# Conditional MLP with per-row expert columns, added to a residual

A Trainium2 kernel in raw Bass, and a series of changes to it. Each change is traced through the code, then its result is given.

The kernel processes the input in blocks of two batch rows: a first layer with GELU, then a second layer whose output columns are shared weights plus the columns of the expert that `index` picks for each row, added to the input. Operands are split into HI and LO parts and multiplied in three matmul terms. The first `PLAIN` blocks use direct products, and the later ones use sums of operand blocks that need fewer products. The sync and scalar queues load data, the tensor engine transposes and multiplies into the PSUM tensors `fc1_ps`, `acc_ps` and `tr_ps`, the scalar engine makes HI parts and GELU, and the vector and GPSIMD engines make LO parts, sums and residual additions. Every order between engines comes from explicit semaphores with counted waits.

## The inputs

The reference program's inputs, by name, type and shape:

~~~text
x: float32 [32, 256, 256]
itok_B_0_15: int32 [32]
L0_cond_fc1_w: float32 [1024, 256]
L0_cond_fc1_b: float32 [1024]
L0_cond_fc2_w: float32 [192, 1024]
L0_cond_fc2_b: float32 [192]
L0_cond_experts_w: float32 [16, 64, 1024]
L0_cond_experts_b: float32 [16, 64]
~~~

## The kernel

This version passes the check below. Parts that the changes do not touch are left out, as marked.

~~~python
from contextlib import ExitStack
import concourse.bass as bass
from concourse import mybir
FP32 = mybir.dt.float32
FP32R = mybir.dt.float32r
BF16 = mybir.dt.bfloat16
ALU = mybir.AluOpType
ACT = mybir.ActivationFunctionType
HI, LO = 0, 1
A, B = 0, 1
def cond_mlp_residual(nc, x, index, fc1_w, fc1_b, fc2_w, fc2_b, experts_w, experts_b, out):
    P = 128
    ROWS, SEQ, DIM = x.shape
    HID = fc1_w.shape[0]
    SHARED = fc2_w.shape[0]
    E, PART = experts_w.shape[0], experts_w.shape[1]
    OUT = SHARED + PART
    R = 2
    T = SEQ // P
    TILES = R * T
    TOK = TILES * P
    BLOCKS = ROWS // R
    D = DIM // P
    K = HID // P
    HALF = K // 2
    GROUPS = 2
    PLAIN = 2
    PAIRS = K // 2
    BANK = 512
    GELUS = 4
    SLOTS = 6
    WARM = 12
    W_A11, W_A12, W_A22, W_S1, W_S2, W_S3, W_S4, W_A21 = range(8)
    X_B11, X_B21, X_B22, X_T1, X_T2, X_T3, X_T4 = range(7)
    S_ORDER = (0, 1, 3, 2)
    BANK_A, BANK_B, BANK_C = (0, 1), 2, 3
    S = 32
    Q = P // S
    XJ = DIM // Q
    HJ = HID // Q
    PA = PART // S
    SA = SHARED // S
    M = TOK // S
    x_blocks = x.rearrange("(n b) (t p) d -> n p (b t) d", b=R, p=P)
    out_blocks = out.rearrange("(n b) (t p) d -> n p (b t) d", b=R, p=P)
    x_pieces = x.rearrange("(n b) (m r) (q j) -> n q r (b m) j", b=R, r=S, q=Q)
    w1_halves = fc1_w.rearrange("(q h p) d -> h p q d", q=Q, p=P)
    w1_pieces = fc1_w.rearrange("(m r) (q j) -> q r m j", r=S, q=Q)
    w2_v = fc2_w.rearrange("(a r) (q j) -> q r a j", r=S, q=Q)
    ctx = ExitStack()
    with ctx:
        def sbuf(name, shape, dtype=FP32):
            return ctx.enter_context(nc.sbuf_tensor(name, shape, dtype))
        def psum(name, shape):
            return ctx.enter_context(nc.psum_tensor(name, shape, FP32))
        def sem(name):
            return ctx.enter_context(nc.semaphore(name))
# ... lines 58 to 83 left out
        x_slot, e_slot = (2, 0), (1, 3)
        fc1_ps = psum("fc1_ps", [P, 4, BANK])
        acc_ps = psum("acc_ps", [P, 2, BANK])
        tr_ps = psum("tr_ps", [P, 2, BANK])
        xt_plain = [xt[:, n, 0:4, :, :].rearrange("p (d v) h t -> p d v (h t)", d=D)
                    for n in range(PLAIN)]
        xt0 = xt_plain[0]
        x0_loaded = [sem(f"x0_loaded{b}") for b in range(R)]
        x_loaded = [sem(f"x_loaded{n}") for n in range(2)]
        xp_loaded = [sem(f"xp_loaded{n}") for n in range(2)]
# ... lines 94 to 104 left out
        gelu_loaded = sem("gelu_loaded")
        x0_tr = sem("x0_tr")
        w1_tr = sem("w1_tr")
        b1_tr = sem("b1_tr")
# ... lines 109 to 117 left out
        tile_filled = sem("tile_filled")
        x0_hi = sem("x0_hi")
        x1_hi = sem("x1_hi")
        w1_hi = sem("w1_hi")
        s_hi = sem("s_hi")
        w2_hi = sem("w2_hi")
        e_hi = sem("e_hi")
        xb_hi = sem("xb_hi")
        xt_hi = sem("xt_hi")
        conv_gelu = sem("conv_gelu")
        s1_copied = sem("s1_copied")
        s5_copied = sem("s5_copied")
        b_copied = sem("b_copied")
        up_gelu = sem("up_gelu")
        c21_gelu = sem("c21_gelu")
        c22_gelu = sem("c22_gelu")
        h_hi = sem("h_hi")
        warm_ready = sem("warm_ready")
        b1_ready = sem("b1_ready")
        x0_lo = sem("x0_lo")
        x1_lo = sem("x1_lo")
        w1_lo = sem("w1_lo")
        s_sq = sem("s_sq")
        s_lo = sem("s_lo")
        plain_lo = sem("plain_lo")
        w2_sq = sem("w2_sq")
        w2_lo = sem("w2_lo")
        e_sq = sem("e_sq")
        e_lo = sem("e_lo")
        x_sq = sem("x_sq")
        t_added = sem("t_added")
        xb_lo = sem("xb_lo")
        c11_added = sem("c11_added")
        v_added = sem("v_added")
        c12_added = sem("c12_added")
        c22_added = sem("c22_added")
        drained = sem("drained")
# ... lines 155 to 158 left out
        def group(n, g):
            return GROUPS * (n - PLAIN) + g
        def pair_at(t, half):
            return PAIRS * PLAIN + 2 * t + half
        def wait_h_lo(engine, q):
            if PAIRS <= q < PAIRS + 2:
                engine.wait_ge(plain_lo, q - PAIRS + 1)
            else:
                engine.wait_ge(h_lo, q + 1 if q < PAIRS else q - 1)
        def chunk_of(q, j):
            return 2 * (q % PAIRS) + j
        def s_bank(s):
            return (S_ORDER.index(s) + 1) % 2
        def additions(b):
            return 2 - b
        def drained_at(n, b, t):
            if n == 0:
                return 2 + b
            per_tile = 1 if n == LAST and b == 1 else 2 * additions(b)
            return 3 + 12 * (n - 1) + 8 * b + per_tile * (t + 1)
        def fc2_end(n, b, r):
            if n == 0:
                return r + 1
            late = (2 if b == 0 else -1) if n == LAST and r >= 2 else 0
            return PAIRS + R * PAIRS * (n - 1) + PAIRS * b + r + late + 1
        def tile_at(n, b):
            return 1 if n == 0 else R * (n - 1) + b + 2
        def acc_bank(n, b, t):
            return fc1_ps[:, BANK_B + t, :] if n == LAST and b == 0 else acc_ps[:, t, :]
        def fc2_columns(b):
            return slice(b * PART, b * PART + OUT)
        def expert_columns(v, b):
            return w2t[:, v, :, b * OUT:b * OUT + PART]
        def both_columns(v, half):
            return w2t[:, v, half * HALF:(half + 1) * HALF, :]\
                .rearrange("p k (s c) -> p s k c", c=PART)[:, 0:1 + OUT // PART:OUT // PART]
        def both_rows(half):
            return tr_ps[:, half, :].rearrange("p (k b c) -> p b k c", k=HALF, b=R)
        LAST = BLOCKS - 1
        LAST_T = group(LAST, GROUPS - 1)
        def feature_chunk(rows, d):
            return rows.rearrange("p (c d) -> p d c", d=D)[:, d, :]
        def bank(i):
            return fc1_ps[:, i, :].rearrange("p (j t) -> p j t", j=2)
        def load_w1(queue, half):
            queue.dma_start(w1_in[:, half * HALF:(half + 1) * HALF, :], w1_halves[half])\
                .then_inc(w1_loaded[half], 16)
        def w1_ps(half, d):
            return acc_ps[:, d, :] if half == 0 else fc1_ps[:, 2 + d, :]
        def x0_row(v, b):
            return xt0[:, :, v, b * SEQ:(b + 1) * SEQ]
        def x0_bank(b):
            return tr_ps[:, b, :].rearrange("p (d t) -> p d t", d=D)
        block = ctx.enter_context(nc.Block())
        @block.sync
        def _(sp):
            def load_experts(n):
                par = n % 2
                numbers = [sp.value_load(index_sb[0:1, R * n + b:R * n + b + 1],
                                         min_val=0, max_val=E - 1) for b in range(R)]
                dst = pieces[:, e_slot[par], :].rearrange("p (a j) -> p a j", j=HJ)
                for b, e in enumerate(numbers):
                    rows = experts_w[bass.ds(e, 1), :, :].rearrange(
                        "o (a r) (q j) -> q r (o a) j", r=S, q=Q)
                    for q in range(Q):
                        sp.dma_start(dst[S * q:S * (q + 1), PA * b:PA * (b + 1), :], rows[q])\
                            .then_inc(e_loaded[par], 16)
                return numbers
            def load_expert_bias(n, numbers):
                par = n % 2
                for b, e in enumerate(numbers):
                    sp.dma_start(e_bias[:, par, b, :],
                                 experts_b[bass.ds(e, 1), :].to_broadcast([P, PART]))\
                        .then_inc(be_loaded[par], 16)
            def load_x(n):
                sp.dma_start(resid[:, n % 2, :, :], x_blocks[n]).then_inc(x_loaded[n % 2], 16)
            def load_x_pieces(n):
                dst = pieces[:, x_slot[n % 2], :].rearrange("p (m j) -> p m j", m=M)
                for q in range(Q):
                    sp.dma_start(dst[S * q:S * (q + 1), :, :], x_pieces[n][q])\
                        .then_inc(xp_loaded[n % 2], 16)
            def store(n, b):
                sp.wait_ge(drained, drained_at(n, b, T - 1))
                ts = slice(b * T, (b + 1) * T)
                sp.dma_start(out_blocks[n][:, ts, :], resid[:, n % 2, ts, :])\
                    .then_inc(stored[n % 2], 16)
            def load_w1_pieces():
                for q in range(Q):
                    sp.dma_start(w1_piece[S * q:S * (q + 1), :, :, :]
                                 .rearrange("p q k j -> p (q k) j"), w1_pieces[q])\
                        .then_inc(w1p_loaded, 16)
            def load_x0(b):
                ts = slice(b * T, (b + 1) * T)
                sp.dma_start(resid[:, 0, ts, :], x_blocks[0][:, ts, :]).then_inc(x0_loaded[b], 16)
            load_x0(0)
            sp.wait_ge(x0_loaded[0], 16)
            load_x0(1)
            load_w1(sp, 1)
            for q in range(Q):
                sp.dma_start(w2_piece[S * q:S * (q + 1), :, :], w2_v[q]).then_inc(w2_loaded, 16)
            sp.wait_ge(index_loaded, 16)
            numbers = load_experts(0)
            load_x_pieces(1)
            load_expert_bias(0, numbers)
            load_x_pieces(2)
            numbers = load_experts(1)
            load_w1_pieces()
            sp.dma_start(bias[:, :], fc2_b.rearrange("(o n) -> o n", o=1).to_broadcast([P, SHARED]))\
                .then_inc(b2_loaded, 16)
            load_expert_bias(1, numbers)
            load_x(1)
            sp.wait_ge(x_sq, D)
            load_x_pieces(3)
            sp.wait_ge(e_sq, R)
            numbers = load_experts(2)
            sp.wait_ge(x_sq, 2 * D)
            load_x_pieces(4)
            sp.wait_ge(resid_ready, 4)
            load_expert_bias(2, numbers)
            store(0, 0)
            for n in range(PLAIN, BLOCKS):
                if n + 3 <= LAST:
                    sp.wait_ge(x_sq, D * (n + 1))
                    load_x_pieces(n + 3)
                store(n - 2, 1)
                sp.wait_ge(stored[n % 2], 16 * R * (n // 2))
                load_x(n)
                if n + 1 <= LAST:
                    sp.wait_ge(e_sq, R * n)
                    numbers = load_experts(n + 1)
                    sp.wait_ge(resid_ready, 4 * n)
                    load_expert_bias(n + 1, numbers)
                store(n - 1, 0)
            store(LAST - 1, 1)
            store(LAST, 0)
            for t in range(T):
                sp.wait_ge(drained, drained_at(LAST, 1, t))
                sp.dma_start(out_blocks[LAST][:, T + t, :], resid[:, LAST % 2, T + t, :])\
                    .then_inc(stored[LAST % 2], 16)
            for par in range(2):
                sp.wait_ge(stored[par], 16 * (R * (BLOCKS // 2) + (par == LAST % 2)))
        @block.gpsimd
        def _(pool):
            def residual(n, b):
                par = n % 2
                if n == 0:
                    pool.wait_ge(x0_loaded[b], 16)
                    pool.wait_ge(x0_tr, R)
                else:
                    pool.wait_ge(x_loaded[par], 16 * ((n + 1) // 2))
                pool.wait_ge(b2_loaded, 16)
                pool.wait_ge(be_loaded[par], 16 * R * (n // 2 + 1))
                rows = resid[:, par, b * T:(b + 1) * T, :]
                nc.gpsimd.tensor_tensor(
                    rows[:, :, 0:SHARED], rows[:, :, 0:SHARED],
                    bias[:, :].unsqueeze(1).to_broadcast([P, T, SHARED]),
                    ALU.add).then_inc(resid_ready, 1)
                nc.gpsimd.tensor_tensor(
                    rows[:, :, SHARED:OUT], rows[:, :, SHARED:OUT],
                    e_bias[:, par, b, :].unsqueeze(1).to_broadcast([P, T, PART]),
                    ALU.add).then_inc(resid_ready, 1)
            def pair_lo(q):
                slot = q % SLOTS
                pool.wait_ge(h_hi, q + 1)
                nc.gpsimd.tensor_tensor(
                    ht[:, slot, LO, :, :].rearrange("p k t -> p (k t)"),
                    gelu[:, q % GELUS, :, :].rearrange("p k t -> p (k t)"),
                    ht[:, slot, HI, :, :].rearrange("p k t -> p (k t)").bitcast(FP32),
                    ALU.subtract).then_inc(h_lo, 1)
            def x_sums_lo(n):
                pool.wait_ge(xt_hi, n - 1)
                nc.gpsimd.tensor_tensor(
                    xt[:, n % 2, X_T1:X_T4 + 1, LO, :], t_sum,
                    xt[:, n % 2, X_T1:X_T4 + 1, HI, :].bitcast(FP32),
                    ALU.subtract).then_inc(xt_lo, 1)
            def weight_rows(part, d):
                rows = w1_piece.rearrange("p q (h l i) (c d) -> p l d (q h) i c", h=2, l=2, d=D)
                return rows[:, part, d]
            def made(s):
                return s_in[:, s].rearrange("p q (h i) c -> p (q h) i c", h=2)
            def weight_sum(s, in0, in1, op):
                nc.gpsimd.tensor_tensor(made(s), in0, in1, op).then_inc(s_added, 1)
            nc.gpsimd.memset(ident[:, :], 0.0).then_inc(ident_zeroed, 1)
            pool.wait_ge(ident_zeroed, 1)
            nc.gpsimd.affine_select(out=ident[:, :], in_=ident[:, :], compare_op=ALU.not_equal,
                                    fill=1.0, base=0, pattern=[[-1, P]], channel_multiplier=1)\
# ... lines 345 to 347 left out
            x_sums_lo(PLAIN)
            pool.wait_ge(w1p_loaded, 16 * Q)
            pool.wait_ge(w1_tr, 2 * D)
            weight_sum(0, weight_rows(1, 0), weight_rows(1, 1), ALU.add)
            pool.wait_ge(s_added, 1)
            weight_sum(1, made(0), weight_rows(0, 0), ALU.subtract)
            pool.wait_ge(s_added, 2)
            weight_sum(3, weight_rows(0, 1), made(1), ALU.subtract)
            weight_sum(2, weight_rows(0, 0), weight_rows(1, 0), ALU.subtract)
# ... lines 357 to 359 left out
                pair_lo(PAIRS + r)
            for b in range(R):
                residual(1, b)
            for n in range(PLAIN, BLOCKS):
                for g in range(GROUPS):
                    t = group(n, g)
                    if t > 0:
                        pair_lo(pair_at(t - 1, 0))
                        pair_lo(pair_at(t - 1, 1))
                    if g == 0 and n + 1 <= LAST:
                        x_sums_lo(n + 1)
                    if g == 1:
                        for b in range(R):
                            residual(n, b)
            pair_lo(pair_at(LAST_T, 0))
            pair_lo(pair_at(LAST_T, 1))
        @block.scalar
        def _(act):
            def x0_high(b):
                act.wait_ge(x0_tr, b + 1)
                nc.scalar.activation(x0_row(HI, b), x0_bank(b), ACT.Copy).then_inc(x0_hi, 1)
            def w1_slots(half, d, v):
                cols = slice(2 * half * P, (2 * half + 2) * P)
                if d == 0:
                    return w1t[:, W_A11:W_A21 + 1:W_A21 - W_A11, v, cols]
                return w1t[:, W_A12:W_A22 + 1, v, cols]
            def w1_high(half, d):
                act.wait_ge(w1_tr, D * half + d + 1)
                src = w1_ps(half, d).rearrange("p (l c) -> p l c", l=2)
                nc.scalar.activation(w1_slots(half, d, HI), src, ACT.Copy).then_inc(w1_hi, 1)
            def s_high(s):
                act.wait_ge(s_sq, S_ORDER.index(s) + 1)
                nc.scalar.activation(w1t[:, W_S1 + s, HI, :],
                                     tr_ps[:, s_bank(s), :], ACT.Copy)\
                    .then_inc(s_hi, 1)
            def w2_high(f):
                act.wait_ge(w2_sq, f + 1)
                nc.scalar.activation(
                    w2t[:, HI, 2 * f:2 * f + 2, PART:OUT],
                    acc_ps[:, f % 2, 0:2 * SHARED].rearrange("p (k c) -> p k c", k=2),
                    ACT.Copy).then_inc(w2_hi, 1)
            def experts_high(n, b):
                act.wait_ge(e_sq, R * n + b + 1)
                if n >= 1:
                    act.wait_ge(fc2_done, fc2_end(n - 1, b, PAIRS - 1))
                nc.scalar.activation(expert_columns(HI, b),
                                     tr_ps[:, b, :].rearrange("p (k c) -> p k c", k=K),
                                     ACT.Copy).then_inc(e_hi, 1)
            def both_experts_high(n, half):
                act.wait_ge(e_sq, 2 * n + half + 1)
                if n == 1:
                    act.wait_ge(fc2_done, 2 * (half + 1))
                nc.scalar.activation(both_columns(HI, half), both_rows(half), ACT.Copy)\
                    .then_inc(e_hi, 1)
            def x_free(n):
                if n < 2 * PLAIN:
                    act.wait_ge(conv_filled, K * (n - 1))
                else:
                    act.wait_ge(p4_filled, group(n - 2, 1) + 1)
            def x1_high(d):
                act.wait_ge(x_sq, d + 1)
                nc.scalar.activation(xt_plain[1][:, d, HI, :], tr_ps[:, d, :], ACT.Copy)\
                    .then_inc(x1_hi, 1)
            def x_high(n):
                x_free(n)
                act.wait_ge(x_sq, D * (n - 1) + 1)
                nc.scalar.activation(xt[:, n % 2, X_B11, HI, :], tr_ps[:, 0, 0:SEQ], ACT.Copy)\
                    .then_inc(xb_hi, 1)
                act.wait_ge(x_sq, D * (n - 1) + 2)
                nc.scalar.activation(xt[:, n % 2, X_B21:X_B22 + 1, HI, :],
                                     tr_ps[:, 1, :].rearrange("p (h t) -> p h t", h=2), ACT.Copy)\
                    .then_inc(xb_hi, 1)
            def b_copy(n):
                act.wait_ge(x_sq, D * (n - 1) + 1)
                if n > PLAIN:
                    act.wait_ge(t_added, 4 * (n - PLAIN) - 2)
                    act.wait_ge(xb_lo, 2 * (n - PLAIN) - 1)
                nc.scalar.activation(b_rows[:, :], tr_ps[:, 0, :], ACT.Copy).then_inc(b_copied, 1)
            def s1_copy(t):
                act.wait_ge(p1_filled, t + 1)
                if t >= 1:
                    act.wait_ge(c11_added, t)
                else:
                    act.wait_ge(s_added, 4)
                nc.scalar.activation(s1, bank(BANK_A[t % 2]), ACT.Copy).then_inc(s1_copied, 1)
            def s5_copy(t):
                act.wait_ge(p5_filled, t + 1)
                if t >= 1:
                    act.wait_ge(c22_added, t)
                nc.scalar.activation(s5, bank(BANK_B), ACT.Copy).then_inc(s5_copied, 1)
            def x_sums_high(n):
                act.wait_ge(t_added, 4 * (n - 1))
                nc.scalar.activation(xt[:, n % 2, X_T1:X_T4 + 1, HI, :], t_sum, ACT.Copy)\
                    .then_inc(xt_hi, 1)
            def gelu_free(q):
                if q >= GELUS:
                    wait_h_lo(act, q - GELUS)
            def pair_high(q):
                if q >= SLOTS:
                    n, r = divmod(q - SLOTS, PAIRS)
                    act.wait_ge(fc2_done, fc2_end(n, R - 1, r))
                nc.scalar.activation(
                    ht[:, q % SLOTS, HI, :, :].rearrange("p k t -> p (k t)"),
                    gelu[:, q % GELUS, :, :].rearrange("p k t -> p (k t)"), ACT.Copy)\
                    .then_inc(h_hi, 1)
            def conv_chunk(c):
                q, j = c // 2, c % 2
                act.wait_ge(conv_filled, c + 1)
                if j == 0:
                    gelu_free(q)
                k = chunk_of(q, j)
                nc.scalar.activation(gelu[:, q % GELUS, j, :], fc1_ps[:, c % 4, :],
                                     ACT.Gelu, bias=b1[:, k:k + 1]).then_inc(conv_gelu, 1)
            def conv_high(q):
                act.wait_ge(conv_gelu, 2 * q + 2)
                pair_high(q)
# ... lines 476 to 485 left out
            def lower_pair(t):
# ... lines 487 to 494 left out
                for j in range(2):
                    k = 4 * (t % 2) + 2 + j
                    nc.scalar.activation(gelu[:, q % GELUS, j, 0:SEQ],
                                         fc1_ps[:, BANK_A[t % 2], j * SEQ:(j + 1) * SEQ],
                                         ACT.Gelu, bias=b1[:, k:k + 1]).then_inc(c21_gelu, 1)
                act.wait_ge(c22_gelu, 2 * t + 2)
                act.wait_ge(c21_gelu, 2 * t + 2)
                pair_high(q)
            act.dma_start(index_sb[:, :], index.rearrange("(o n) -> o n", o=1))\
                .then_inc(index_loaded, 16)
            load_w1(act, 0)
            act.dma_start(b1_in[:, :].rearrange("k (q c) -> k q c", q=Q),
                          fc1_b.rearrange("(q k c) -> k q c", q=Q, c=S))\
                .then_inc(b1_loaded, 16)
            act.wait_ge(ident_ready, 1)
            nc.scalar.activation(gelu[:, 0, 0, 0:1], ident[:, 0:1], ACT.Gelu)\
                .then_inc(gelu_loaded, 1)
            act.wait_ge(gelu_loaded, 1)
            x0_high(0)
            for d in range(D):
                w1_high(0, d)
            x0_high(1)
            for d in range(D):
                w1_high(1, d)
            act.wait_ge(b1_ready, 1)
            conv_chunk(0)
            conv_chunk(1)
            w2_high(0)
            w2_high(1)
            conv_chunk(2)
            w2_high(2)
            conv_chunk(3)
            w2_high(3)
            conv_high(0)
            conv_chunk(4)
            for half in range(2):
                both_experts_high(0, half)
            conv_chunk(5)
            conv_high(1)
            conv_chunk(6)
            for d in range(D):
                x1_high(d)
            conv_chunk(7)
            conv_high(2)
            b_copy(PLAIN)
# ... lines 540 to 588 left out
        def _(dve):
            def x0_low(b):
                dve.wait_ge(x0_hi, b + 1)
                nc.vector.tensor_tensor(x0_row(LO, b), x0_bank(b), x0_row(HI, b).bitcast(FP32),
                                        ALU.subtract).then_inc(x0_lo, 1)
            def w1_slots(half, d, v):
                cols = slice(2 * half * P, (2 * half + 2) * P)
                if d == 0:
                    return w1t[:, W_A11:W_A21 + 1:W_A21 - W_A11, v, cols]
                return w1t[:, W_A12:W_A22 + 1, v, cols]
            def w1_low(half, d):
                dve.wait_ge(w1_hi, D * half + d + 1)
                src = w1_ps(half, d).rearrange("p (l c) -> p l c", l=2)
                nc.vector.tensor_tensor(w1_slots(half, d, LO), src,
                                        w1_slots(half, d, HI).bitcast(FP32), ALU.subtract)\
                    .then_inc(w1_lo, 1)
            def s_square(s):
                dve.wait_ge(s_added, S_ORDER.index(s) + 1)
                nc.vector.transpose(
                    tr_ps[:, s_bank(s), :].rearrange("p (i q c) -> p i q c", i=HALF, c=S),
                    s_in[:, s].rearrange("p q i c -> p i q c")).then_inc(s_sq, 1)
            def s_low(s):
                dve.wait_ge(s_hi, S_ORDER.index(s) + 1)
                nc.vector.tensor_tensor(w1t[:, W_S1 + s, LO, :], tr_ps[:, s_bank(s), :],
                                        w1t[:, W_S1 + s, HI, :].bitcast(FP32), ALU.subtract)\
                    .then_inc(s_lo, 1)
# ... lines 615 to 625 left out
            def w2_low(f):
                dve.wait_ge(w2_hi, f + 1)
                k = 2 * f
                nc.vector.tensor_tensor(
                    w2t[:, LO, k:k + 2, PART:OUT],
                    acc_ps[:, f % 2, 0:2 * SHARED].rearrange("p (k c) -> p k c", k=2),
                    w2t[:, HI, k:k + 2, PART:OUT].bitcast(FP32), ALU.subtract)\
                    .then_inc(w2_lo, 1)
# ... lines 634 to 642 left out
            def experts_low(n, b):
                dve.wait_ge(e_hi, R * n + b + 1)
                nc.vector.tensor_tensor(expert_columns(LO, b),
                                        tr_ps[:, b, :].rearrange("p (k c) -> p k c", k=K),
                                        expert_columns(HI, b).bitcast(FP32), ALU.subtract)\
                    .then_inc(e_lo, 1)
# ... lines 649 to 657 left out
            def both_experts_low(n, half):
                dve.wait_ge(e_hi, 2 * n + half + 1)
                nc.vector.tensor_tensor(both_columns(LO, half), both_rows(half),
                                        both_columns(HI, half).bitcast(FP32), ALU.subtract)\
                    .then_inc(e_lo, 1)
            def x_square(n, d):
                par = n % 2
                if d == 0:
                    dve.wait_ge(xp_loaded[par], 16 * Q * ((n + 1) // 2))
                src = pieces[:, x_slot[par], :].rearrange("p (m c d) -> p d m c", m=M, d=D)
                nc.vector.transpose(tr_ps[:, d, :].rearrange("p (m c) -> p m c", c=S),
                                    src[:, d, :, :]).then_inc(x_sq, 1)
            def x_sum(o, in0, in1):
                nc.vector.tensor_tensor(t_sum[:, o, :], in0, in1, ALU.subtract)\
                    .then_inc(t_added, 1)
            def plain_low(q):
                dve.wait_ge(h_hi, q + 1)
                nc.vector.tensor_tensor(
                    ht[:, q % SLOTS, LO, :, :].rearrange("p k t -> p (k t)"),
                    gelu[:, q % GELUS, :, :].rearrange("p k t -> p (k t)"),
                    ht[:, q % SLOTS, HI, :, :].rearrange("p k t -> p (k t)").bitcast(FP32),
                    ALU.subtract).then_inc(plain_lo, 1)
            def x1_low(d):
                dve.wait_ge(x1_hi, d + 1)
                nc.vector.tensor_tensor(xt_plain[1][:, d, LO, :], tr_ps[:, d, :],
                                        xt_plain[1][:, d, HI, :].bitcast(FP32), ALU.subtract)\
                    .then_inc(x1_lo, 1)
            def x_sums_first(n):
                if n > PLAIN:
                    dve.wait_ge(xt_lo, n - PLAIN)
                dve.wait_ge(b_copied, n - 1)
                x_sum(0, b_rows[:, SEQ:2 * SEQ], b_rows[:, 0:SEQ])
                dve.wait_ge(xb_hi, 2 * (n - 1))
                x_sum(2, tr_ps[:, 1, SEQ:2 * SEQ], b_rows[:, SEQ:2 * SEQ])
            def x_sums_last(n):
                dve.wait_ge(t_added, 4 * (n - PLAIN) + 1)
                x_sum(1, tr_ps[:, 1, SEQ:2 * SEQ], t_sum[:, 0, :])
                dve.wait_ge(t_added, 4 * (n - PLAIN) + 3)
                x_sum(3, tr_ps[:, 1, 0:SEQ], t_sum[:, 1, :])
# ... lines 697 to 709 left out
            def add_c11(t):
                dve.wait_ge(s1_copied, t + 1)
                dve.wait_ge(p2_filled, t + 1)
                if t >= 1:
                    dve.wait_ge(up_gelu, 2 * t)
                nc.vector.tensor_tensor(upper[:, :, 0:SEQ], bank(BANK_C), s1, ALU.add)\
                    .then_inc(c11_added, 1)
            def add_v(t):
                dve.wait_ge(p6_filled, t + 1)
                dve.wait_ge(s5_copied, t + 1)
                if t >= 1:
                    dve.wait_ge(c12_added, t)
                nc.vector.tensor_tensor(v_sum, bank(BANK_A[t % 2]), s5, ALU.add)\
                    .then_inc(v_added, 1)
            def add_c12(t):
                dve.wait_ge(p3_filled, t + 1)
                dve.wait_ge(v_added, t + 1)
                nc.vector.tensor_tensor(upper[:, :, SEQ:2 * SEQ], bank(BANK_C), v_sum,
                                        ALU.add).then_inc(c12_added, 1)
            def add_c22(t):
                dve.wait_ge(p7_filled, t + 1)
                if t >= 1:
                    dve.wait_ge(c22_gelu, 2 * t)
                nc.vector.tensor_tensor(c22, bank(BANK_A[t % 2]), s5, ALU.add)\
                    .then_inc(c22_added, 1)
            def drain_first(b):
# ... lines 736 to 747 left out
                else:
                    nc.vector.tensor_tensor(dst, src, dst, ALU.add).then_inc(drained, 1)
            def drain_last():
                dve.wait_ge(resid_ready, 4 * LAST + 4)
# ... lines 752 to 759 left out
            def drain(n, b):
                dve.wait_ge(resid_ready, 4 * n + 2 * b + 2)
                for t in range(T):
# ... lines 763 to 767 left out
                    for v in (HI, LO):
# ... lines 769 to 778 left out
                        else:
                            nc.vector.tensor_tensor(dst, src, dst, ALU.add).then_inc(drained, 1)
            nc.vector.memset(warm_in[:, :], 0.0).then_inc(warm_ready, 1)
            x0_low(0)
            for d in range(D):
                w1_low(0, d)
            dve.wait_ge(b1_tr, 1)
            nc.vector.tensor_copy(b1[:, :], fc1_ps[:, 3, 0:K]).then_inc(b1_ready, 1)
            x0_low(1)
            for d in range(D):
# ... lines 789 to 875 left out
                    dve.wait_ge(e_lo, R * n + 1)
                    for d in range(D):
                        x_square(n + 2, d)
                add_c22(t)
            drain(LAST - 1, 1)
            experts_square(LAST, 1)
            experts_low(LAST, 1)
            drain(LAST, 0)
            drain_last()
        @block.tensor
        def _(pe):
            def transposes(dst, tiles):
                for c, tile in enumerate(tiles):
                    last = nc.tensor.transpose(dst[:, c * P:(c + 1) * P], tile, ident[:, :])
                return last
            def warm(times):
                bits = warm_in[:, :].bitcast(BF16)
                for _ in range(times):
                    nc.tensor.matmul(fc1_ps[:, 2, 0:2 * P], bits[:, 0:P], bits,
                                     start=True, stop=True)
            def x0_banks(b):
                pe.wait_ge(x0_loaded[b], 16)
                transposes(tr_ps[:, b, :], [feature_chunk(resid[:, 0, b * T + t, :], d)
                                            for d in range(D) for t in range(T)]).then_inc(x0_tr, 1)
            def w1_bank(half, d):
                dst = w1_ps(half, d).rearrange("p (k q c) -> p q k c", q=Q, c=S)
                for q in range(Q):
                    last = nc.tensor.transpose(
                        dst[:, q], feature_chunk(w1_in[:, half * HALF + q, :], d), ident[:, :])
                return last
            def conv_operand(j, d, v):
                m = 2 * (j // 4) + j % 2
                slot = ((W_A11, W_A12), (W_A21, W_A22))[j // 2 % 2][d]
                return w1t[:, slot, v, m * P:(m + 1) * P]
            def conv_chunk(c):
                k = chunk_of(c // 2, c % 2)
                if 2 <= c < 4:
                    pe.wait_ge(w1_lo, c + 1)
                if c >= 4:
                    pe.wait_ge(conv_gelu, c - 3)
                terms = [(d, w, v) for d in range(D) for w, v in ((HI, HI), (HI, LO), (LO, HI))]
                for at, (d, w, v) in enumerate(terms):
                    last = nc.tensor.matmul(fc1_ps[:, c % 4, :], conv_operand(k, d, w),
                                            xt_plain[c // K][:, d, v, :],
                                            start=(at == 0), stop=(at == len(terms) - 1))
                last.then_inc(conv_filled, 1)
            def first(c, b, d, w, v):
                return nc.tensor.matmul(fc1_ps[:, c, b * SEQ:(b + 1) * SEQ], conv_operand(c, d, w),
                                        xt0[:, d, v, b * SEQ:(b + 1) * SEQ],
                                        start=(b == 0 and d == 0 and w == v), stop=True,
                                        skip_group_check=True)
            def product(n, g, dst, w, o, fresh):
                for j in range(2):
                    ms = slice((2 * g + j) * P, (2 * g + j + 1) * P)
                    for at, (wv, xv) in enumerate(((HI, HI), (HI, LO), (LO, HI))):
                        last = nc.tensor.matmul(
                            fc1_ps[:, dst, j * SEQ:(j + 1) * SEQ], w1t[:, w, wv, ms],
                            xt[:, n % 2, o, xv, :], start=(fresh and j == 0 and at == 0),
                            stop=True, skip_group_check=True)
                return last
            def product4(t):
                n, g = t // 2 + PLAIN, t % 2
                pe.wait_ge(c22_added, t + 1)
                product(n, g, BANK_A[t % 2], W_A22, X_T4, False).then_inc(p4_filled, 1)
            def fc2_first(r, first, count):
                for u in range(first, first + count):
# ... lines 942 to 952 left out
                    for at, (v, w) in enumerate(((HI, HI), (HI, LO), (LO, HI))):
                        last = nc.tensor.matmul(
                            dst, ht[:, r, v, j, ts], w2t[:, w, k, fc2_columns(b)],
                            start=(r == 0 and u % (2 * T) == 0 and at == 0), stop=True,
                            skip_group_check=True)
                    if u == 7:
                        last.then_inc(fc2_done, 1)
                    elif r == PAIRS - 1 and u == 3:
                        last.then_inc(tile_filled, 1)
            def fc2(n, b, r):
                q = PAIRS * n + r
# ... lines 964 to 968 left out
                for u in range(2 * T):
# ... lines 970 to 979 left out
                    acc = acc_bank(n, b, t)
                    nc.tensor.matmul(acc.rearrange("p (v o) -> p v o", v=2),
                                     ht[:, q % SLOTS, HI, j, ts], w2t[:, :, k, fc2_columns(b)],
                                     start=(k == 0), stop=True, skip_group_check=True)
                    last = nc.tensor.matmul(acc[:, OUT:2 * OUT],
                                            ht[:, q % SLOTS, LO, j, ts],
                                            w2t[:, HI, k, fc2_columns(b)],
                                            start=False, stop=True, skip_group_check=True)
                    if u == 3:
                        last.then_inc(fc2_done, 1)
                    elif r == PAIRS - 1 and u == 2:
                        last.then_inc(tile_filled, 1)
            def fc2_last(t, r):
                q = PAIRS * LAST + r
                wait_h_lo(pe, q)
                if r == 0:
                    pe.wait_ge(e_lo, R * LAST + 2)
                    pe.wait_ge(drained, drained_at(LAST - 1, 1, t))
                ts = slice((T + t) * P, (T + t + 1) * P)
                for j in range(2):
                    k = chunk_of(q, j)
                    for v, w in ((HI, HI), (HI, LO), (LO, HI)):
                        last = nc.tensor.matmul(acc_ps[:, t, 0:OUT], ht[:, q % SLOTS, v, j, ts],
                                                w2t[:, w, k, fc2_columns(1)],
                                                start=(k == 0 and v == HI and w == HI), stop=True,
                                                skip_group_check=True)
                if t == T - 1 and r != 2:
                    last.then_inc(fc2_done, 1)
                elif r == PAIRS - 1:
                    last.then_inc(tile_filled, 1)
            pe.wait_ge(warm_ready, 1)
            warm(WARM)
            pe.wait_ge(ident_ready, 1)
            x0_banks(0)
            pe.wait_ge(w1_loaded[0], 16)
            for d in range(D):
                w1_bank(0, d).then_inc(w1_tr, 1)
            x0_banks(1)
            pe.wait_ge(b1_loaded, 16)
            nc.tensor.transpose(fc1_ps[:, 3, 0:K], b1_in[:, :], ident[0:K, 0:K]).then_inc(b1_tr, 1)
            pe.wait_ge(x0_hi, 1)
            for d in range(D):
                pe.wait_ge(w1_hi, d + 1)
                for c in range(2):
                    first(c, 0, d, HI, HI)
                pe.wait_ge(x0_lo, 1)
                for c in range(2):
                    first(c, 0, d, HI, LO)
            for d in range(D):
                pe.wait_ge(w1_lo, d + 1)
                for c in range(2):
                    first(c, 0, d, LO, HI)
            pe.wait_ge(w1_loaded[1], 16)
            pe.wait_ge(b1_ready, 1)
            for d in range(D):
                w1_bank(1, d).then_inc(w1_tr, 1)
            pe.wait_ge(x0_hi, 2)
            for c in range(2):
                for w, v in ((HI, HI), (LO, HI), (HI, LO)):
                    if v == LO:
                        pe.wait_ge(x0_lo, 2)
                    for d in range(D):
                        last = first(c, 1, d, w, v)
                last.then_inc(conv_filled, 1)
            conv_chunk(2)
            conv_chunk(3)
# ... lines 1046 to 1057 left out
            for n in range(PLAIN, BLOCKS):
                for g in range(GROUPS):
# ... lines 1060 to 1067 left out
                    else:
                        pe.wait_ge(conv_gelu, PLAIN * K - 3 + t)
                    product(n, g, a, W_A11, X_B11, True).then_inc(p1_filled, 1)
                    if t == 0:
                        fc2(n - 1, g, 0)
                    if t > 0:
                        pe.wait_ge(c12_added, t)
                    else:
                        pe.wait_ge(conv_gelu, PLAIN * K)
                    product(n, g, BANK_C, W_A12, X_B21, True).then_inc(p2_filled, 1)
                    if g == 0:
                        pe.wait_ge(xt_lo, n - 1)
                    if t > 0:
                        pe.wait_ge(s5_copied, t)
                    else:
                        pe.wait_ge(s_lo, 1)
                    product(n, g, BANK_B, W_S1, X_T1, True).then_inc(p5_filled, 1)
                    if t > 0:
                        fc2(n - 1, g, 0)
# ... lines 1087 to 1092 left out
                    if t == 0:
                        pe.wait_ge(s_lo, 3)
                    product(n, g, BANK_C, W_S4, X_B22, True).then_inc(p3_filled, 1)
                    fc2(n - 1, g, 2)
                    pe.wait_ge(v_added, t + 1)
# ... lines 1098 to 1114 left out
_INS = ["x", "itok_B_0_15", "L0_cond_fc1_w", "L0_cond_fc1_b", "L0_cond_fc2_w", "L0_cond_fc2_b",
        "L0_cond_experts_w", "L0_cond_experts_b"]
def kernel(**inputs):
# ... lines 1118 to 1122 left out
    for name in _INS:
        a = np.ascontiguousarray(inputs[name])
        arrays[f"in_{name}"] = a
        args.append(nc.dram_tensor(f"in_{name}", a.shape, mybir.dt.from_np(a.dtype),
                                   kind="ExternalInput").ap())
    out = nc.dram_tensor("out", arrays["in_x"].shape, FP32, kind="ExternalOutput").ap()
# ... lines 1129 to 1132 left out
~~~

## The check

Each version is built for the chip and then run in the instruction-level simulator with its race detector on. The run must end, and the outputs must be finite and agree with the reference within bounds. A version can fail by a data race (a PSUM bank conflict among them), a semaphore race, a deadlock, NaN or inf, wrong values, a read of memory that it has not written, or a refusal by the build. The simulator fills memory that was never written with NaN and refuses most reads of bytes that still belong to an earlier tile.

## Change 1, to the kernel above

~~~diff
--- before.py
+++ after.py
@@ -29,7 +29,7 @@
     BANK = 512
     GELUS = 4
     SLOTS = 6
-    WARM = 12
+    WARM, FILL = 12, 4
     W_A11, W_A12, W_A22, W_S1, W_S2, W_S3, W_S4, W_A21 = range(8)
     X_B11, X_B21, X_B22, X_T1, X_T2, X_T3, X_T4 = range(7)
     S_ORDER = (0, 1, 3, 2)
@@ -133,6 +133,7 @@
         c22_gelu = sem("c22_gelu")
         h_hi = sem("h_hi")
         warm_ready = sem("warm_ready")
+        warmed = sem("warmed")
         b1_ready = sem("b1_ready")
         x0_lo = sem("x0_lo")
         x1_lo = sem("x1_lo")
@@ -251,7 +252,7 @@
                 ts = slice(b * T, (b + 1) * T)
                 sp.dma_start(resid[:, 0, ts, :], x_blocks[0][:, ts, :]).then_inc(x0_loaded[b], 16)
             load_x0(0)
-            sp.wait_ge(x0_loaded[0], 16)
+            sp.wait_ge(x0_loaded[0], 2)
             load_x0(1)
             load_w1(sp, 1)
             for q in range(Q):
@@ -891,8 +892,9 @@
             def warm(times):
                 bits = warm_in[:, :].bitcast(BF16)
                 for _ in range(times):
-                    nc.tensor.matmul(fc1_ps[:, 2, 0:2 * P], bits[:, 0:P], bits,
-                                     start=True, stop=True)
+                    last = nc.tensor.matmul(fc1_ps[:, 2, 0:2 * P], bits[:, 0:P], bits,
+                                            start=True, stop=True)
+                return last
             def x0_banks(b):
                 pe.wait_ge(x0_loaded[b], 16)
                 transposes(tr_ps[:, b, :], [feature_chunk(resid[:, 0, b * T + t, :], d)
@@ -1008,9 +1010,11 @@
                 elif r == PAIRS - 1:
                     last.then_inc(tile_filled, 1)
             pe.wait_ge(warm_ready, 1)
-            warm(WARM)
+            warm(WARM - 3).then_inc(warmed, 1)
+            warm(3)
             pe.wait_ge(ident_ready, 1)
             x0_banks(0)
+            warm(FILL)
             pe.wait_ge(w1_loaded[0], 16)
             for d in range(D):
                 w1_bank(0, d).then_inc(w1_tr, 1)
~~~

The change lowers the sync queue's wait on `x0_loaded[0]` before `load_x0(1)` from 16 to 2, adds a `warmed` increment inside the warm-up matmuls, and issues `warm(FILL)` after `x0_banks(0)`. Two things are to be checked: whether `fc1_ps` bank 2 holds nothing still needed when `warm(FILL)` writes it, and whether a wait for 2 on `x0_loaded[0]` is a sound point in that DMA's completion count.

`warm` writes zero products into `fc1_ps[:, 2, 0:2 * P]`, 256 columns of bank 2. The four `warm(FILL)` matmuls stand between `x0_banks(0)`, which writes `tr_ps`, and `w1_bank(0, d)`, which writes `acc_ps`. Bank 2 is next filled by `w1_bank(1, 0)` on the same engine, whose matmuls complete in program order, and `w1_high(1, 0)` reads it only behind `w1_tr` at 3. Nothing live is overwritten.

`load_x0(0)` is one DMA over 128 partitions with `.then_inc(x0_loaded[b], 16)`. The Trainium skill, page "DMA: Bandwidth & Descriptors", says that the 16 counts up to 16 engines that finish independently, so only the full count means that all data has landed. At `sp.wait_ge(x0_loaded[0], 2)` fourteen of the sixteen increments may be missing: the wait can pass inside the DMA it names, and the race detector refuses that.

On a chip no data would be harmed. `load_x0(1)` fills other tiles of `resid`, and `x0_banks(0)` and `residual` still wait for 16.

Verdict: it fails with a semaphore race.

Result: the version failed with a semaphore race.

~~~text
SemaphoreRace: SP (I-54) waits for semaphore $100 x0_loaded0 >= 2, which can be met part-way through SP (I-52) (incremented it to 16): on hardware the wait may pass before all of it has landed.
~~~

## Change 2, to the kernel above

~~~diff
--- before.py
+++ after.py
@@ -303,7 +303,7 @@
                 par = n % 2
                 if n == 0:
                     pool.wait_ge(x0_loaded[b], 16)
-                    pool.wait_ge(x0_tr, R)
+                    pool.wait_ge(x0_tr, D)
                 else:
                     pool.wait_ge(x_loaded[par], 16 * ((n + 1) // 2))
                 pool.wait_ge(b2_loaded, 16)
@@ -375,9 +375,10 @@
             pair_lo(pair_at(LAST_T, 1))
         @block.scalar
         def _(act):
-            def x0_high(b):
-                act.wait_ge(x0_tr, b + 1)
-                nc.scalar.activation(x0_row(HI, b), x0_bank(b), ACT.Copy).then_inc(x0_hi, 1)
+            def x0_high(d):
+                act.wait_ge(x0_tr, d + 1)
+                nc.scalar.activation(xt0[:, d, HI, :], tr_ps[:, d, :], ACT.Copy)\
+                    .then_inc(x0_hi, 1)
             def w1_slots(half, d, v):
                 cols = slice(2 * half * P, (2 * half + 2) * P)
                 if d == 0:
~~~

The change makes `x0_high` take `d`, copying `tr_ps[:, d, :]` into `xt0[:, d, HI, :]`, and has `residual` wait for `x0_tr` to reach `D`. Two things are to be checked: whether the bank layout that `x0_banks` writes is the one `x0_high` reads, and whether everything `x0_low(b)` reads through `x0_row(HI, b)` is written once `x0_hi` reaches `b + 1`.

`x0_banks(b)` fills `tr_ps[:, b, :]` in the order `for d in range(D) for t in range(T)`, so bank `b` holds one batch row with all its feature chunks. `xt_plain` splits four slots into `(d v)` with `v` HI or LO, so `D` is 2 and a bank holds 256 tokens of `d = 0`, then 256 of `d = 1`. The new `x0_high(0)` copies bank 0 into `xt0[:, 0, HI, :]`, which puts row 0's second chunk into row 1's columns. The layouts disagree, a fault in the values. The count in `residual` is unchanged, since `R` is also 2.

`x0_low(0)` waits only for `x0_hi` at 1 and reads `x0_row(HI, 0)`, which is `xt0[:, :, HI, 0:SEQ]` for both `d`. At that count only `d = 0` is written. `x0_high(1)` writes `d = 1`, behind two `w1_high(0, d)` calls and `x0_tr` at 2, while `x0_low(0)` directly follows the vector engine's memset. Half of what it reads from `xt` was never written. This is met before the misplaced values reach any output.

Verdict: it reads memory that it has not written, or goes out of bounds.

Result: the version read memory that it had not written, or went out of bounds.

~~~text
RuntimeError: Attempt to read data for sbuf tensor xt (id: 8) accessed memory that's partially uninitialized
~~~

## Change 3, to the kernel above

~~~diff
--- before.py
+++ after.py
@@ -29,7 +29,7 @@
     BANK = 512
     GELUS = 4
     SLOTS = 6
-    WARM = 12
+    WARM, FILL = 12, 4
     W_A11, W_A12, W_A22, W_S1, W_S2, W_S3, W_S4, W_A21 = range(8)
     X_B11, X_B21, X_B22, X_T1, X_T2, X_T3, X_T4 = range(7)
     S_ORDER = (0, 1, 3, 2)
@@ -133,6 +133,7 @@
         c22_gelu = sem("c22_gelu")
         h_hi = sem("h_hi")
         warm_ready = sem("warm_ready")
+        warmed = sem("warmed")
         b1_ready = sem("b1_ready")
         x0_lo = sem("x0_lo")
         x1_lo = sem("x1_lo")
@@ -251,7 +252,7 @@
                 ts = slice(b * T, (b + 1) * T)
                 sp.dma_start(resid[:, 0, ts, :], x_blocks[0][:, ts, :]).then_inc(x0_loaded[b], 16)
             load_x0(0)
-            sp.wait_ge(x0_loaded[0], 16)
+            sp.wait_ge(warmed, 1)
             load_x0(1)
             load_w1(sp, 1)
             for q in range(Q):
@@ -891,8 +892,9 @@
             def warm(times):
                 bits = warm_in[:, :].bitcast(BF16)
                 for _ in range(times):
-                    nc.tensor.matmul(fc1_ps[:, 2, 0:2 * P], bits[:, 0:P], bits,
-                                     start=True, stop=True)
+                    last = nc.tensor.matmul(fc1_ps[:, 2, 0:2 * P], bits[:, 0:P], bits,
+                                            start=True, stop=True)
+                return last
             def x0_banks(b):
                 pe.wait_ge(x0_loaded[b], 16)
                 transposes(tr_ps[:, b, :], [feature_chunk(resid[:, 0, b * T + t, :], d)
@@ -1008,9 +1010,11 @@
                 elif r == PAIRS - 1:
                     last.then_inc(tile_filled, 1)
             pe.wait_ge(warm_ready, 1)
-            warm(WARM)
+            warm(WARM - 3).then_inc(warmed, 1)
+            warm(3)
             pe.wait_ge(ident_ready, 1)
             x0_banks(0)
+            warm(FILL)
             pe.wait_ge(w1_loaded[0], 16)
             for d in range(D):
                 w1_bank(0, d).then_inc(w1_tr, 1)
~~~

The change starts `load_x0(1)` on a new semaphore `warmed`, incremented by the ninth warm-up matmul, instead of on `x0_loaded[0]`, and adds `warm(FILL)` after `x0_banks(0)`. Two things are to be checked: whether `warmed` is reached without anything the sync queue issues after its wait, and whether `fc1_ps` bank 2 holds no live data when `warm(FILL)` writes it.

`warm(WARM - 3).then_inc(warmed, 1)` puts the increment on the ninth warm-up matmul. Ahead of it the tensor engine has no wait but `pe.wait_ge(warm_ready, 1)`, which the vector engine's memset of `warm_in` raises without a wait of its own. Neither needs a transfer from the sync queue, so `sp.wait_ge(warmed, 1)` is met. `load_x0(1)` may then be issued with `load_x0(0)` still in flight. Their slices `slice(b * T, (b + 1) * T)` of `resid` are disjoint, they count on `x0_loaded[0]` and `x0_loaded[1]`, and `x0_banks(b)` waits for 16 on its own semaphore.

`warm(FILL)` writes 256 columns of `fc1_ps` bank 2, which until then holds only the zero products of the earlier `warm` calls. `x0_banks(0)` writes `tr_ps`, and `w1_bank(0, d)` writes `acc_ps`. `w1_bank(1, 0)` later fills all 512 columns of bank 2, and the Trainium skill, page "PSUM — Partial Sum Buffer", states that PSUM writes of matmuls land in issue order. `w1_high(1, 0)` reads the bank behind `w1_tr` at 3, so it sees the weights.

Verdict: it passes the check.

Result: the version passed the check.

## Change 4, on top of change 3

This one passes the check and is taken as given; later changes start from it.

~~~diff
--- before.py
+++ after.py
@@ -252,7 +252,7 @@
                 ts = slice(b * T, (b + 1) * T)
                 sp.dma_start(resid[:, 0, ts, :], x_blocks[0][:, ts, :]).then_inc(x0_loaded[b], 16)
             load_x0(0)
-            sp.wait_ge(warmed, 1)
+            sp.wait_ge(x0_loaded[0], 16)
             load_x0(1)
             load_w1(sp, 1)
             for q in range(Q):
~~~

## Change 5, on top of change 4

~~~diff
--- before.py
+++ after.py
@@ -248,12 +248,10 @@
                     sp.dma_start(w1_piece[S * q:S * (q + 1), :, :, :]
                                  .rearrange("p q k j -> p (q k) j"), w1_pieces[q])\
                         .then_inc(w1p_loaded, 16)
-            def load_x0(b):
+            for b in range(R):
                 ts = slice(b * T, (b + 1) * T)
                 sp.dma_start(resid[:, 0, ts, :], x_blocks[0][:, ts, :]).then_inc(x0_loaded[b], 16)
-            load_x0(0)
             sp.wait_ge(x0_loaded[0], 16)
-            load_x0(1)
             load_w1(sp, 1)
             for q in range(Q):
                 sp.dma_start(w2_piece[S * q:S * (q + 1), :, :], w2_v[q]).then_inc(w2_loaded, 16)
@@ -304,7 +302,7 @@
                 par = n % 2
                 if n == 0:
                     pool.wait_ge(x0_loaded[b], 16)
-                    pool.wait_ge(x0_tr, R)
+                    pool.wait_ge(x0_tr, D)
                 else:
                     pool.wait_ge(x_loaded[par], 16 * ((n + 1) // 2))
                 pool.wait_ge(b2_loaded, 16)
~~~

The change issues both first-block loads in a loop before the sync queue's wait on `x0_loaded[0]`, drops `load_x0`, and has `residual` wait for `x0_tr` to reach `D` instead of `R`. Two things are to be checked: whether the two loads in flight have disjoint destinations in `resid` and separate semaphores, and whether `x0_tr` at `D` means both `x0_banks` calls have read `resid`.

The loop issues two DMAs into `resid[:, 0, ts, :]` with `ts` equal to `0:T` and then `T:2 * T`, and adds 16 to `x0_loaded[0]` and to `x0_loaded[1]`. The destinations share no byte, and each semaphore belongs to one transfer, so early increments of one cannot fill the other's count. `sp.wait_ge(x0_loaded[0], 16)` asks for a full count and now stands after both. `x0_banks(b)` waits for 16 on its own semaphore before it reads. The new names `b` and `ts` disturb no helper, since `store`, `load_experts` and `load_expert_bias` bind their own.

`xt_plain` divides four slots into `(d v)` with `v` HI or LO, so `D` is 2, the same number as `R`. `x0_banks(0)` and `x0_banks(1)` each add 1 to `x0_tr` on their last transpose. The Trainium skill, page "TensorE: Matmul & The Clock Gate", says that matmuls, of which a transpose is one, complete in program order. A count of 2 therefore means that both calls have read `resid`, and `residual(0, b)` may add into it in place.

Verdict: it passes the check.

Result: the version passed the check.
